# A change to a kernel

A Trainium2 kernel in Tile for eight cores. Each change is traced through the code before it is run; then its result is given, and at the end why.

## The inputs

From the reference program:

~~~python
kernel_name = 'mk_conv_seq_d1_conv_nhwc96_fe286c'
_drawn_inputs = setup_float32
def setup_float32(seed: int = 0):
    np.random.seed(seed)
    _w = jnp.asarray
    def _rec_inputs():
        import jax
        import jax.numpy as jnp
        _gk = jax.random.key(0)
        x = -9.26e-05 + 0.9999 * jax.random.normal(jax.random.fold_in(_gk, 1), (8, 512, 96, 96), jnp.float32)
        return x
    x = _rec_inputs()
    def _L0_conv_setup():
        import jax, jax.numpy as jnp
        import numpy as np
        B, C, H, W = (8, 512, 96, 96)
        CQ = C // 8
        NEG = jnp.float32(1e+30)
        ks = jax.random.split(jax.random.key(0), 8)
        s = 0.05
        return {'x': jax.random.normal(ks[0], (B, C, H, W), jnp.float32), 'Wq': jax.random.normal(ks[1], (CQ, C), jnp.float32) * s, 'bq': jnp.zeros((CQ,), jnp.float32), 'Wk': jax.random.normal(ks[2], (CQ, C), jnp.float32) * s, 'bk': jnp.zeros((CQ,), jnp.float32), 'Wv': jax.random.normal(ks[3], (C, C), jnp.float32) * s, 'bv': jnp.zeros((C,), jnp.float32), 'gamma': jnp.full((1,), 0.1, jnp.float32)}
    _L0_conv_all = _L0_conv_setup()
    _L0_conv_in = {k: v for k, v in _L0_conv_all.items() if k in ('Wq', 'bq', 'Wk', 'bk', 'Wv', 'bv', 'gamma', )}
    del _L0_conv_all
    return {
        "x": x,
        "L0_conv_Wq": _L0_conv_in["Wq"],
        "L0_conv_bq": _L0_conv_in["bq"],
        "L0_conv_Wk": _L0_conv_in["Wk"],
        "L0_conv_bk": _L0_conv_in["bk"],
        "L0_conv_Wv": _L0_conv_in["Wv"],
        "L0_conv_bv": _L0_conv_in["bv"],
        "L0_conv_gamma": _L0_conv_in["gamma"],
    }
def setup_float32(seed=0):
    import zlib
    import numpy as np
    out = dict(_drawn_inputs(seed))
    spreads = {'L0_conv_bq': (0.0, 0.321), 'L0_conv_bk': (0.0, 0.8), 'L0_conv_bv': (0.0, 0.8)}
    factors = {}
    for name, (base, spread) in spreads.items():
        noise = np.random.default_rng([zlib.crc32(name.encode()), seed]).standard_normal(out[name].shape)
        drawn = base * np.exp(spread * noise) if base else spread * noise
        out[name] = jnp.asarray(drawn.astype(out[name].dtype))
    for name, factor in factors.items():
        out[name] = (out[name] * factor).astype(out[name].dtype)
    return out
def setup_inputs():
    return {k: jnp.asarray(v).astype(jnp.bfloat16) for k, v in setup_float32(0).items()}
~~~

## The kernel

This version passes the check below.

~~~python
import concourse.bass as bass
from concourse import mybir
from concourse.libnrt import (
    PhysicalAddress,
    get_dma_mask_from_physical,
    logical_to_physical_core_id,
)
from concourse.masks import make_identity
BF = mybir.dt.bfloat16
F32 = mybir.dt.float32
ACT = mybir.ActivationFunctionType
ALU = mybir.AluOpType
AX = mybir.AxisListType
C = 512
H = 96
HW = H * H
P = 128
KC = C // P
R8 = 8
NBLK = H // R8
RING = 6
PIECE = 4
LOOKAHEAD = 3
def input_shard_spec():
    return {"x": (("core_a", "core_b", "hbm"), None, None, None)}
class Funnel:
    def __init__(self, tc, cc, ring):
        self.tc, self.cc, self.ring = tc, cc, ring
        self.recv = cc.sems[: len(ring)]
        self.credit = cc.sems[len(ring) : 2 * len(ring)]
    def send(self, k, total_rounds, src):
        tc, cc = self.tc, self.cc
        nb = len(self.ring)
        s = k % nb
        buf = self.ring[s]
        ahead = k + LOOKAHEAD
        if nb <= ahead < total_rounds:
            a = ahead % nb
            for arm in tc.SwitchCoreId([mybir.EngineType.Pool], n=128):
                if arm.logical % 8 == 0:
                    if ahead >= 2 * nb:
                        cc.wait_inc(self.credit[a], 2, block_collective=True)
                    cc.remote_sem_update_broadcast(self.credit[a], release=[self.ring[a][:]])
        for arm in tc.SwitchCoreId([mybir.EngineType.Pool], n=128):
            rank = arm.logical % 8
            base = arm.logical - rank
            phys = [logical_to_physical_core_id(base + r, arm.node_id_4) for r in range(8)]
            masks = {r: get_dma_mask_from_physical(phys[r], phys[0]) for r in range(1, 8)}
            if rank == 0:
                if k == 0:
                    cc.wait_entry_barrier(synchronizes=[b[:] for b in self.ring])
                if k == total_rounds - 1:
                    for a in range(nb):
                        cc.wait_inc(self.credit[a], 2, block_collective=True)
                total = sum(bin(m).count("1") for m in masks.values())
                cc.wait_inc(self.recv[s], total, acquire=[buf[:]])
            else:
                pa = PhysicalAddress.from_phys(phys[0], node_id=arm.node_id_4)
                if k >= nb:
                    cc.wait_inc(self.credit[s], 2, block_collective=True)
                cc.remote_dma(
                    buf[:, rank - 1, :],
                    src,
                    remote_sem=self.recv[s],
                    pid=pa.pnc,
                    routing_id=pa.rid,
                    dma_engine_mask=masks[rank],
                )
        return buf
class Pinned:
    def __init__(self, tc, engine):
        self._tc, self._engine, self.pin = tc, engine, True
    def __getattr__(self, name):
        call = getattr(self._engine, name)
        def pinned(*args, **kwargs):
            ins = call(*args, **kwargs)
            return self._tc.keep_in_program_order(ins) if self.pin else ins
        return pinned
def kernel(tc, ins, outs):
    nc = tc.nc
    out = outs[0]
    x_in = ins["x"]
    is0 = nc.partition_id() == 0
    B8 = R8 * H
    pe, act, dve, pool = (Pinned(tc, e) for e in (nc.tensor, nc.scalar, nc.vector, nc.gpsimd))
    with (
        tc.sbuf_pool(name="main", bufs=1) as mp,
        tc.sbuf_pool(name="vt", bufs=3) as vtp,
        tc.sbuf_pool(name="stage", bufs=2) as stp,
        tc.psum_pool(name="psB", bufs=2) as psB,
    ):
        x = [mp.tile([P, HW], BF, name=f"x{k}") for k in range(KC)]
        eH = mp.tile([H, HW], BF, name="eH")
        eW = mp.tile([H, HW], BF, name="eW")
        vcolA = mp.tile([P, HW], BF, name="vcolA")
        slots = [mp.tile([P, B8], BF, name=f"vrow{i}") for i in range(NBLK)]
        wvT = mp.tile([P, KC, C], BF, name="wvT")
        ident = mp.tile([P, P], BF, name="ident")
        gbv = mp.tile([P, KC], F32, name="gbv")
        fW = mp.tile([H, H], BF, name="fW")
        idh = ident[0:H, 0:H]
        banks, turn = [], [0]
        def psa(i=None):
            if not banks:
                return psA.tile([P, 2, 512], F32, name="a")
            if i is None:
                i = turn[0] % 3
                turn[0] += 1
            return banks[i]
        def psb(dt=BF):
            return psB.tile([P, 512 if dt == F32 else 1024], dt, name="b")
        def two(ap):
            return ap.rearrange("p (b x) -> p b x", b=2)
        def four(ap):
            return ap.rearrange("p (b r w) -> p b r w", b=2, r=4)
        def blk(t, i):
            return t[:, i * B8 : (i + 1) * B8]
        def pblk(ps, n=P):
            return ps[0:n, :, 0 : 4 * H]
        def pblk4(ps, n=P):
            return pblk(ps, n).rearrange("p b (r w) -> p b r w", r=4)
        def psub(ps, j, n=P):
            return ps[0:n, j // 4, (j % 4) * H : (j % 4 + 1) * H]
        def colview(t, h0, n, np_=P):
            return t[0:np_, :].rearrange("p (w h) -> p h w", h=H)[:, h0 : h0 + n, :]
        def bc8(ap):
            return ap.unsqueeze(2).to_broadcast([H, R8, H])
        def v_matmul(c, i, bank=None):
            ps = psa(bank)
            for b in range(2):
                t0 = (i * 2 + b) * 4 * H
                for k in range(KC):
                    pe.matmul(ps[:, b, 0 : 4 * H], wvT[:, k, c * P : (c + 1) * P], x[k][:, t0 : t0 + 4 * H], start=k == 0, stop=k == KC - 1)
            return ps
        def v_col(i, vcol, ps):
            act.copy(colview(vcol, i * R8, R8).rearrange("p (b r) w -> p b r w", b=2), pblk4(ps))
        def v_row(slot, ps):
            dve.tensor_copy(out=two(slot[:]), in_=pblk(ps))
        def transpose_rows(v):
            tp = psb()
            for j in range(R8):
                pe.transpose(tp[0:H, j * P : (j + 1) * P], v[:, j * H : (j + 1) * H], ident[:])
            return tp
        def rows_evac(tp, vt=None):
            vt = vtp.tile([H, R8, P], BF, name="vt") if vt is None else vt
            act.copy(vt[:].rearrange("p r c -> p (r c)"), tp[0:H, :])
            return vt
        def direct_rows(c, i):
            ps = psa()
            for j in range(R8):
                t0 = (i * R8 + j) * H
                for k in range(KC):
                    pe.matmul(ps[0:H, j // 4, (j % 4) * P : (j % 4 + 1) * P], x[k][:, t0 : t0 + H], wvT[:, k, c * P : (c + 1) * P], start=k == 0, stop=k == KC - 1)
            return ps
        def direct_evac(ps):
            vt = vtp.tile([H, R8, P], BF, name="vt")
            act.copy(vt[:].rearrange("p (b r) c -> p b (r c)", b=2), ps[0:H])
            return vt
        def apply(vt, e, i, base=None, bank=None):
            ps = psa(bank)
            for b in range(2):
                if base is not None:
                    pe.matmul(ps[:, b, 0 : 4 * H], ident[:], base[:, b * 4 : b * 4 + 4, :], start=True, stop=False)
                for r in range(4):
                    j = b * 4 + r
                    col = i * R8 + j
                    first = base is None
                    pe.matmul(psub(ps, j), vt[:, j, :], e[:, col * H : (col + 1) * H], start=first, stop=first or r == 3)
            return ps
        def x_cols(c, i):
            return x[c][:].rearrange("p (h w) -> p w h", h=H)[:, i * R8 : (i + 1) * R8, :]
        def h_add(c, i, vcol, ps):
            dve.scalar_tensor_tensor(
                four(blk(vcol, i)), pblk4(ps), gbv[:, c : c + 1], x_cols(c, i).rearrange("p (b r) h -> p b r h", b=2), ALU.add, ALU.add
            )
        def h_bias(c, i, vcol, ps):
            act.activation(two(blk(vcol, i)), pblk(ps), ACT.Identity, bias=gbv[:, c : c + 1])
        def transpose_e(e, i):
            tp = psb()
            for j in range(R8):
                pe.transpose(tp[0:H, j * H : (j + 1) * H], e[:, (i * R8 + j) * H : (i * R8 + j + 1) * H], idh)
            return tp
        def e_evac(e, i, tp):
            act.copy(blk(e, i), tp[0:H, 0:B8])
        def w_scale(i, engine=dve):
            e3 = blk(eW, i).rearrange("p (r w) -> p r w", r=R8)
            engine.tensor_tensor(e3, e3, bc8(fW[:, i * R8 : (i + 1) * R8]), ALU.mult)
        def subtract(ps, nm):
            for b in range(2):
                pe.matmul(
                    ps[0:H, b, 0 : 4 * H], idh, nm[:, b * 4 : b * 4 + 4].unsqueeze(2).to_broadcast([H, 4, H]), start=False, stop=True, skip_group_check=True
                )
        with tc.sbuf_pool(name="ph1", bufs=1) as p1, tc.psum_pool(name="psF", bufs=1) as psF:
            banks += [psF.tile([P, 2, 512], F32, name=f"a{i}") for i in range(3)]
            QC = p1.tile([P, HW], BF, name="QC")
            KN = p1.tile([P, HW], BF, name="KN")
            QB = [p1.tile([P, B8], BF, name=f"QB{i}") for i in range(3)]
            wqkT = p1.tile([P, KC, P], BF, name="wqkT")
            identf = p1.tile([H, H], F32, name="identf")
            mask4 = p1.tile([H, 4 * H], BF, name="mask4")
            b16 = p1.tile([P, 1], BF, name="b16")
            bqk = p1.tile([P, 1], F32, name="bqk")
            g16 = p1.tile([P, 1], BF, name="g16")
            gam = p1.tile([P, 1], F32, name="gam")
            warm = p1.tile([P, 1], F32, name="warm")
            bv16 = p1.tile([P, KC], BF, name="bv16")
            nmW = p1.tile([H, H], BF, name="nmW")
            nmWT = p1.tile([H, H], BF, name="nmWT")
            sW = p1.tile([H, H], F32, name="sW")
            sWT = p1.tile([H, H], F32, name="sWT")
            nmH = p1.tile([H, H], BF, name="nmH")
            nm = p1.tile([H, H], BF, name="nm")
            dW = p1.tile([H, H], F32, name="dW")
            wW = p1.tile([H, H], F32, name="wW")
            sH = p1.tile([H, H], F32, name="sH")
            rS = p1.tile([H, H], F32, name="rS")
            fWT = p1.tile([H, H], BF, name="fWT")
            wtree = eH[:].bitcast(F32).rearrange("p (r w) -> p r w", w=48)
            vtx = p1.tile([H, R8, P], BF, name="vtx")
            make_identity(nc, ident[:])
            nc.vector.memset(warm[:], 0.0)
            nc.scalar.activation(warm[:], warm[:], ACT.Exp)
            wqk_nat = vcolA[:, 0:C]
            wv_nat = vcolA[:, C : C + KC * C].rearrange("p (o c) -> p o c", o=KC)
            nc.scalar.dma_start(out=wqk_nat[0:64, :], in_=ins["L0_conv_Wq"][:, :])
            nc.scalar.dma_start(out=wqk_nat[64:128, :], in_=ins["L0_conv_Wk"][:, :])
            for h0, h1 in ((0, 8), (8, 16), (16, 24), (24, 32), (32, 48), (48, 64), (64, 80), (80, 96)):
                for k in range(KC):
                    nc.sync.dma_start(
                        out=x[k][:, h0 * H : h1 * H], in_=x_in[0, k * P : (k + 1) * P, h0:h1].rearrange("c h w -> c (h w)")
                    )
            with nc.allow_non_contiguous_dma(reason="small per-partition vectors"):
                nc.scalar.dma_start(out=b16[0:64, :], in_=ins["L0_conv_bq"][:].unsqueeze(1))
                nc.scalar.dma_start(out=b16[64:128, :], in_=ins["L0_conv_bk"][:].unsqueeze(1))
                nc.scalar.dma_start(out=wv_nat, in_=ins["L0_conv_Wv"][:, :].rearrange("(o p) c -> p o c", p=P))
                nc.scalar.dma_start(out=g16[:], in_=ins["L0_conv_gamma"][:].unsqueeze(0).to_broadcast([P, 1]))
                nc.scalar.dma_start(out=bv16[:], in_=ins["L0_conv_bv"][:].rearrange("(k p) -> p k", p=P))
            t = psb()
            for k in range(KC):
                nc.tensor.transpose(t[:, k * P : (k + 1) * P], wqk_nat[:, k * P : (k + 1) * P], ident[:])
            for q in QB:
                dve.memset(q[64:128, :].bitcast(F32), 0.0)
            dve.tensor_copy(out=wqkT[:], in_=t[:, 0 : KC * P].rearrange("p (k c) -> p k c", k=KC))
            dve.memset(KN[64:128, 0 : 4 * B8].bitcast(F32), 0.0)
            dve.tensor_copy(out=bqk[:], in_=b16[:])
            nc.gpsimd.memset(KN[64:128, 4 * B8 : HW].bitcast(F32), 0.0)
            nc.gpsimd.memset(QC[64:128, :].bitcast(F32), 0.0)
            def gamma_setup():
                dve.tensor_copy(out=gam[:], in_=g16[:])
                dve.tensor_scalar(gbv[:], bv16[:], gam[:, 0:1], None, ALU.mult)
            def wv_setup():
                for k in range(KC):
                    t = psb()
                    for o in range(KC):
                        pe.transpose(t[:, o * P : (o + 1) * P], wv_nat[:, o, k * P : (k + 1) * P], ident[:])
                    if k % 2:
                        dve.tensor_scalar(wvT[:, k, :], t[:, 0:C], gam[:, 0:1], None, ALU.mult)
                    else:
                        act.activation(wvT[:, k, :], t[:, 0:C], ACT.Copy, scale=gam[:, 0:1])
                dve.tensor_copy(out=identf[:], in_=idh)
                for r in range(4):
                    dve.tensor_scalar(mask4[:, r * H : (r + 1) * H], idh, -1e30, None, ALU.mult)
            def cols(i):
                return slice(i * R8, (i + 1) * R8)
            def rows3(e, i):
                return blk(e, i).rearrange("p (r w) -> p r w", r=R8)
            def qk(i):
                ps = psa()
                for b in range(2):
                    t0 = (i * 2 + b) * 4 * H
                    for k in range(KC):
                        pe.matmul(ps[:, b, 0 : 4 * H], wqkT[:, k, :], x[k][:, t0 : t0 + 4 * H], start=k == 0, stop=k == KC - 1)
                return ps
            def qk_evac(i, ps):
                q = QB[i % 3]
                act.activation(two(q[0:64, :]), ps[0:64, :, 0 : 4 * H], ACT.Identity, bias=bqk[0:64, 0:1])
                dve.tensor_scalar(two(blk(KN, i)[0:64]), ps[64:128, :, 0 : 4 * H], bqk[64:128, 0:1], None, ALU.add)
            def q_col(i):
                q = QB[i % 3][0:64, :]
                if i < NBLK - 2:
                    pool.tensor_copy(
                        out=QC[0:64, :].rearrange("p (w h) -> p w h", h=H)[:, :, i * R8 : (i + 1) * R8], in_=q.rearrange("p (h w) -> p w h", h=R8)
                    )
                else:
                    dve.tensor_copy(out=colview(QC, i * R8, R8, 64), in_=q.rearrange("p (h w) -> p h w", h=R8))
            def e_row(i):
                ps = psa()
                for j in range(R8):
                    pe.matmul(psub(ps, j, H), QB[i % 3][:, j * H : (j + 1) * H], KN[:, (i * R8 + j) * H : (i * R8 + j + 1) * H], start=j % 4 == 0, stop=j % 4 == 3)
                dve.tensor_reduce(nmW[:, cols(i)].rearrange("p (b r) -> p b r", b=2), pblk4(ps, H), AX.X, ALU.max, negate=True)
                top = nmW[:, cols(i)].rearrange("p (b r) -> p b r", b=2).unsqueeze(3).to_broadcast([H, 2, 4, H])
                dve.tensor_tensor(pblk4(ps, H), pblk4(ps, H), top, ALU.add)
                return ps
            def e_row_exp(i, ps):
                act.activation(two(blk(eW, i)), pblk(ps, H), ACT.Exp)
                e3 = rows3(eW, i)
                t = wtree[:, cols(i), :]
                pool.tensor_tensor(t, e3[:, :, 0:48], e3[:, :, 48:96], ALU.add)
                pool.tensor_tensor(t[:, :, 0:24], t[:, :, 0:24], t[:, :, 24:48], ALU.add)
                pool.tensor_tensor(t[:, :, 0:12], t[:, :, 0:12], t[:, :, 12:24], ALU.add)
            def e_row_sum(i):
                s = slice(i * 4 * R8, (i + 1) * 4 * R8)
                dve.tensor_reduce(sW[:, s], wtree[:, s, 0:12], AX.X, ALU.add)
            vq = list(range(NBLK))
            vpend = []
            def v0_mm(bank=None):
                i = vq.pop(0)
                if bank is not None:
                    vpend.append((i, v_matmul(0, i, bank)))
                    return
                halves = [psb(F32) for b in range(2)]
                for b, ps in enumerate(halves):
                    t0 = (i * 2 + b) * 4 * H
                    for k in range(KC):
                        pe.matmul(ps[:, 0 : 4 * H], wvT[:, k, 0:P], x[k][:, t0 : t0 + 4 * H], start=k == 0, stop=k == KC - 1)
                vpend.append((i, halves))
            def v0_evac():
                while vpend:
                    i, ps = vpend.pop(0)
                    if not isinstance(ps, list):
                        v_col(i, vcolA, ps)
                        act.copy(two(slots[i][:]), pblk(ps))
                        continue
                    for b, half in enumerate(ps):
                        act.copy(colview(vcolA, i * R8 + b * 4, 4), half[:, 0 : 4 * H].rearrange("p (r w) -> p r w", r=4))
                        act.copy(slots[i][:, b * 4 * H : (b + 1) * 4 * H], half[:, 0 : 4 * H])
            def h_energy(i):
                ps = psa(i % 2)
                kc = KN[:].rearrange("p (g w) -> p w g", w=H)
                for b in range(2):
                    pe.matmul(ps[0:H, b, 0 : 4 * H], idh, mask4[:], start=True, stop=False)
                    for r in range(4):
                        w = i * R8 + b * 4 + r
                        pe.matmul(ps[0:H, b, r * H : (r + 1) * H], QC[:, w * H : (w + 1) * H], kc[:, w, :], start=False, stop=r == 3)
                return ps
            energy = {}
            for i in range(NBLK + 2):
                ep = e_row(i - 2) if i >= 2 else None
                qp = qk(i) if i < NBLK else None
                v0_evac()
                if qp is not None:
                    qk_evac(i, qp)
                if i == NBLK:
                    v0_mm()
                if i == NBLK + 1:
                    energy = {0: h_energy(0), 1: h_energy(1)}
                if ep is not None:
                    e_row_exp(i - 2, ep)
                if i == 0:
                    gamma_setup()
                if i == 1:
                    wv_setup()
                if 0 <= i - 1 < NBLK:
                    q_col(i - 1)
                if 2 <= i < NBLK:
                    v0_mm()
                if i in (9, 13):
                    e_row_sum(0 if i == 9 else 1)
            def h_exp(i, ps):
                s = cols(i)
                subtract(ps, nm[:, s])
                act.activation(wW[:, s], dW[:, s], ACT.Exp)
                act.activation(two(blk(eH, i)), pblk(ps, H), ACT.Exp)
            def h_rows(i):
                vts[i] = rows_evac(transpose_rows(blk(vcolA, i)), vtx if i % 4 == 3 else None)
            def w_sums():
                e_row_sum(2)
                tp = psb(F32)
                pe.transpose(tp[0:H, 0:H], sW[:], identf[:])
                dve.tensor_copy(out=sWT[:], in_=tp[0:H, 0:H])
            def h_stats(i, ps, j):
                if i is not None:
                    s = cols(i)
                    dve.tensor_reduce(nmH[:, s].rearrange("p (b r) -> p b r", b=2), pblk4(ps, H), AX.X, ALU.max, negate=True)
                if i == 0:
                    tp = psb()
                    pe.transpose(tp[0:H, 0:H], nmW[:], idh)
                    dve.tensor_copy(out=nmWT[:], in_=tp[0:H, 0:H])
                if j >= 0:
                    t = cols(j)
                if j >= 1:
                    dve.tensor_tensor(rS[:, t], sWT[:, t], wW[:, t], ALU.mult)
                if i is not None:
                    dve.tensor_tensor(nm[:, s], nmH[:, s], nmWT[:, s], ALU.min)
                if j >= 0:
                    dve.tensor_reduce(sH[:, t], rows3(eH, j), AX.X, ALU.add)
                if i is not None:
                    dve.tensor_tensor(dW[:, s], nm[:, s], nmWT[:, s], ALU.subtract)
                if i == 1:
                    h_exp(1, ps)
                    w_sums()
                    dve.tensor_tensor(rS[:, t], sWT[:, t], wW[:, t], ALU.mult)
                if j >= 0:
                    dve.tensor_tensor(rS[:, t], rS[:, t], sH[:, t], ALU.add)
                    dve.reciprocal(rS[:, t], rS[:, t])
            def h_scale(j, engine):
                t = cols(j)
                e3 = rows3(eH, j)
                pool.tensor_tensor(fWT[:, t], wW[:, t], rS[:, t], ALU.mult)
                engine.tensor_tensor(e3, e3, bc8(rS[:, t]), ALU.mult)
            vts, outs_ps = {}, {}
            def by_act(i):
                return i % 2 == 0 and i < NBLK - 3
            def h_finish(i):
                (h_bias if by_act(i) else h_add)(0, i, vcolA, outs_ps.pop(i))
            def h_apply(i, bank=2):
                outs_ps[i] = apply(vts.pop(i), eH, i, x_cols(0, i) if by_act(i) else None, bank)
            n = NBLK
            tps = {}
            for i in range(NBLK):
                ps = energy.pop(i)
                if i >= 4:
                    h_apply(i - 4)
                if 1 <= i < NBLK - 1:
                    energy[i + 1] = h_energy(i + 1)
                h_stats(i, ps, i - 1)
                if i >= 1:
                    h_scale(i - 1, pool)
                if i - 3 in tps:
                    e_evac(eH, i - 3, tps.pop(i - 3))
                if i - 4 in outs_ps and by_act(i - 4):
                    h_finish(i - 4)
                if i != 1:
                    h_exp(i, ps)
                if i == 0:
                    v0_mm(2)
                if i == 1:
                    v0_evac()
                if i in (1, 2):
                    h_rows(i - 1)
                if i >= 2:
                    h_rows(i)
                if i >= 2:
                    tps[i - 2] = transpose_e(eH, i - 2)
                if i - 4 in outs_ps:
                    h_finish(i - 4)
            h_apply(n - 4, 0)
            h_stats(None, None, n - 1)
            e_evac(eH, n - 3, tps.pop(n - 3))
            h_apply(n - 3, 2)
            h_finish(n - 4)
            h_scale(n - 1, dve)
            e_evac(eH, n - 2, transpose_e(eH, n - 2))
            tp = psb()
            pe.transpose(tp[0:H, 0:H], fWT[:], idh)
            dve.tensor_copy(out=fW[:], in_=tp[0:H, 0:H])
            h_finish(n - 3)
            for i in range(3):
                w_scale(i, pool)
            e_evac(eH, n - 1, transpose_e(eH, n - 1))
            h_apply(n - 2, 1)
            vtw0 = rows_evac(transpose_rows(slots[0]))
            h_finish(n - 2)
            h_apply(n - 1, 0)
            e_evac(eW, 0, transpose_e(eW, 0))
            h_finish(n - 1)
            banks.clear()
        with tc.sbuf_pool(name="ph2", bufs=1, reuse_waits="tile") as p2, tc.psum_pool(name="psA", bufs=3, reuse_waits="tile") as psA:
            vcolB = p2.tile([P, HW], BF, name="vcolB")
            ring = [p2.tile([P, 7, PIECE * H], BF, name=f"ring{i}") for i in range(RING)]
            vcols = [vcolA, vcolB]
            with tc.collective(replica_groups=[list(range(8))], shared_outs=[b[:] for b in ring], sems=2 * RING) as cc:
                fn = Funnel(tc, cc, ring)
                held = {i: slots[i] for i in range(NBLK)}
                incol = {}
                free = []
                rounds = 0
                for c in range(KC):
                    vcol, ncol = vcols[c % 2], vcols[(c + 1) % 2]
                    order = [*incol, *held] + [i for i in range(NBLK) if i not in held and i not in incol]
                    vorder = [i for i in range(NBLK) if i not in incol.values()] + list(incol.values())
                    nheld, nincol, dead = {}, {}, []
                    work = []
                    hvt = {}
                    def v_step(i):
                        assert i not in incol.values()
                        ps = v_matmul(c + 1, i)
                        v_col(i, ncol, ps)
                        if free and (not dead or free[0][1] + 2 < rounds // 2):
                            nheld[i] = free.pop(0)[0]
                            v_row(nheld[i], ps)
                        elif dead:
                            nincol[i] = dead.pop(0)
                            dve.tensor_copy(out=colview(vcol, nincol[i] * R8, R8).rearrange("p (b r) w -> p b r w", b=2), in_=pblk4(ps))
                    def h_pre(i):
                        hvt[i] = rows_evac(transpose_rows(blk(ncol, i)))
                    def h_fin(i):
                        h_add(c + 1, i, ncol, apply(hvt.pop(i), eH, i))
                    if c + 1 < KC:
                        work += [(1.6, v_step, i) for i in vorder]
                        work += [(0.52, h_pre, 0)]
                        for i in range(NBLK):
                            if i + 1 < NBLK:
                                work += [(0.52, h_pre, i + 1)]
                            work += [(0.4, h_fin, i)]
                    total = sum(w[0] for w in work)
                    per = total / NBLK
                    done = 0.0
                    def advance(to):
                        nonlocal done
                        while work and done + work[0][0] / 2 <= to:
                            cost, f, i = work.pop(0)
                            f(i)
                            done += cost
                    def pre(i):
                        if i in incol:
                            rows = colview(ncol, incol.pop(i) * R8, R8)
                            tp = psb()
                            for j in range(R8):
                                pe.transpose(tp[0:H, j * P : (j + 1) * P], rows[:, j, :], ident[:])
                            return rows_evac(tp)
                        if i in held:
                            return rows_evac(transpose_rows(held[i]))
                        return direct_evac(direct_rows(c, i))
                    nxt = vtw0 if c == 0 else pre(order[0])
                    for n, i in enumerate(order):
                        vt = nxt
                        ps = apply(vt, eW, i)
                        dst = held[i] if i in held else stp.tile([P, B8], BF, name="stage")
                        dve.pin = c == 0 and n == 0
                        dve.tensor_tensor(four(dst[:]), pblk4(ps), colview(vcol, i * R8, R8).rearrange("p (b r) w -> p b r w", b=2), ALU.add)
                        cs = slice(c * P, (c + 1) * P)
                        nc.sync.dma_start(
                            cond=is0, cond_hint=True, out=out[0, cs, i * R8 : (i + 1) * R8].rearrange("c h w -> c (h w)"), in_=dst[:]
                        )
                        for p0 in range(0, R8, PIECE):
                            buf = fn.send(rounds, KC * H // PIECE, dst[:, p0 * H : (p0 + PIECE) * H])
                            rounds += 1
                            hs = slice(i * R8 + p0, i * R8 + p0 + PIECE)
                            nc.sync.dma_start(cond=is0, cond_hint=True, out=out[1:8, cs, hs].rearrange("b c h w -> c b (h w)"), in_=buf[:])
                        for e in (pe, act, dve):
                            e.pin = False
                        dead.append(i)
                        if i in held:
                            free.append((held[i], rounds // 2))
                        if n + 1 < NBLK:
                            if c == 0:
                                dve.pin = True
                                if 1 <= n < NBLK - 2:
                                    w_scale(order[n + 2])
                                dve.pin = False
                                e_evac(eW, order[n + 1], transpose_e(eW, order[n + 1]))
                            nxt = pre(order[n + 1])
                        advance(per * (n + 1))
                    advance(1e9)
                    held, incol = nheld, nincol
~~~

## The check

Each version is built for the chip and then run in the instruction-level simulator with its race detector on. The run must end, and the outputs must be finite and agree with the reference within bounds. A version can fail by a data race, a semaphore race, a deadlock, NaN or inf, wrong values, a read of memory that it has not written, or a refusal by the build. The simulator fills memory that was never written with NaN and refuses most reads of bytes that still belong to an earlier tile. Tile gives a tile its slot at its first write; tiles of one tag take their slots in the order in which the code first writes them, while other ready work may be reordered; a deadlock over slots is found when the kernel is built.

## Change 1, to the kernel above

~~~diff
--- before.py
+++ after.py
@@ -123,6 +123,8 @@
             return ps[0:n, j // 4, (j % 4) * H : (j % 4 + 1) * H]
         def colview(t, h0, n, np_=P):
             return t[0:np_, :].rearrange("p (w h) -> p h w", h=H)[:, h0 : h0 + n, :]
+        def inview(t, b):
+            return t[:, :].rearrange("p (w h) -> p w h", h=H)[:, :, b * R8 : (b + 1) * R8]
         def bc8(ap):
             return ap.unsqueeze(2).to_broadcast([H, R8, H])
         def v_matmul(c, i, bank=None):
@@ -481,7 +483,11 @@
                             v_row(nheld[i], ps)
                         elif dead:
                             nincol[i] = dead.pop(0)
-                            dve.tensor_copy(out=colview(vcol, nincol[i] * R8, R8).rearrange("p (b r) w -> p b r w", b=2), in_=pblk4(ps))
+                            into = inview(vcol, nincol[i])
+                            for b in range(2):
+                                dve.tensor_copy(
+                                    out=into[:, b * 4 * H // R8 : (b + 1) * 4 * H // R8, :], in_=ps[:, b, 0 : 4 * H].rearrange("p (q h) -> p q h", h=R8)
+                                )
                     def h_pre(i):
                         hvt[i] = rows_evac(transpose_rows(blk(ncol, i)))
                     def h_fin(i):
@@ -504,10 +510,10 @@
                             done += cost
                     def pre(i):
                         if i in incol:
-                            rows = colview(ncol, incol.pop(i) * R8, R8)
+                            rows = inview(ncol, incol.pop(i))
                             tp = psb()
                             for j in range(R8):
-                                pe.transpose(tp[0:H, j * P : (j + 1) * P], rows[:, j, :], ident[:])
+                                pe.transpose(tp[0:H, j * P : (j + 1) * P], rows[:, j * H // R8 : (j + 1) * H // R8, :], ident[:])
                             return rows_evac(tp)
                         if i in held:
                             return rows_evac(transpose_rows(held[i]))
~~~

### Trace

1. The diff, hunk by hunk.
- Hunk 1 adds `inview(t, b)`: `t` as `p w h`, all 96 w, h from `b * R8` to `(b + 1) * R8`; shape [128, 96, 8].
- Hunk 2, in `v_step`: the parking copy of a V block into a dead block of `vcol` becomes two DVE copies, one per PSUM bank of `ps`, each [128, 48, 8].
- Hunk 3, in `pre`: the eight PE transposes read [128, 12, 8] slices of `inview(ncol, ...)` instead of [128, 96] rows of `colview`. Output tile `tp` (tag b) is unchanged. No semaphore, pool or tag changes.

2. Which bytes does `inview` cover? The old `colview(vcol, 8*B, 8)` holds offsets w·96 + 8B + r, w 0..95, r 0..7. `inview(vcol, B)` holds q·96 + 8B + h with the same ranges. For B=0 both cover 0..7, 96..103, up to 9120..9127; for B=11 both end at 9120+95 = 9215, the last element. The footprint is identical and within HW = 9216.

3. Is the index multiplied by 8 twice or not at all? The old call passed `nincol[i] * R8` and `incol.pop(i) * R8`. The new calls pass the bare block and `inview` multiplies once. Block 5 gives 40..47 in both.

4. Slice arithmetic of the write. `b * 4 * H // R8` evaluates left to right: b=0 gives 0:48, b=1 gives 48:96. The source `ps[:, b, 0 : 4 * H]` has 384 elements, rearranged to 48 × 8. Shapes agree. The loop's `b` is local to `v_step` and does not disturb `inview`'s parameter.

5. Does the reader undo the new permutation? `v_matmul` puts row j, column w of the block at linear e = 96j + w, with bank e // 384. The write stores e at (e // 8)·96 + 8B + e % 8.
- j=0 reads q 0:12, so e 0..95.
- j=5 reads q 60:72, so e 480..575, which is row 5.
- j=7 reads q 84:96, so e 672..767.
Each slice walks q then h, hence e rises by one. Row 4 begins at q=48, exactly where bank 1's copy begins. Every transpose receives row j in w order, as `transpose_rows(held[i])` does.

6. Does another reader take parked blocks in the old layout? In the next channel block, parked data sits in `ncol`. `vorder` puts the blocks in `incol.values()` last and `v_step` asserts that its block has been popped; only then does `v_col` overwrite it. `h_pre` and `h_fin` follow all `v_step` entries in `work`. The sole reader is `pre`, which changed together with the writer.

7. Can the parking overwrite a block still needed by the output add? `dead.append(i)` follows the DVE add reading `colview(vcol, i * R8, R8)`. Both are tracked tile accesses on the same bytes, so Tile orders the later copies after the read, and orders the transposes after both copies. The extra copy adds one DVE instruction with no new wait on another engine's slot; `ps` is released after both, and nothing upstream of them needs that bank.

8. Operand legality. The DVE copy has one PSUM fp32 input and a bf16 SBUF output with 16-byte runs, which the Trainium skill allows: PSUM reads take any dtype at its alignment. Dim 0 remains the partition step.

9. Is a 3-D transposed operand acceptable? `pe.transpose` yields `in.T @ identity`, so [128, 12, 8] is the stationary side with 96 columns and steps 96 and 1. The Trainium skill's SBUF page says an operand is one start address and step/count pairs in a 4-D layout, so three dims fit. A fast weight load needs 128 weights and does not apply at 96. Existing matmuls take 3-D moving operands against 2-D outputs; that shows flattening for the moving side only. Whether the builder's transpose insists on a 2-D `in_` is decided in lines not printed.

10. Output side of the transposes: each writes [96, 128] bf16 at unit step, even length, starting at j·256 bytes, so pairs fill aligned words. Eight fill 2048 bytes, one bank, unchanged.

11. Weighing. Layout, footprint and ordering all agree, and no fault is certain on any schedule. The riskiest new access is the stationary read `rows[:, j * H // R8 : (j + 1) * H // R8, :]`; step 5 closes its values and step 9 its encoding, leaving only an unseen shape check in the builder. The forecast is a pass.

Verdict before the run: it passes the check (chance of passing: 84 in 100).

### Result

The version was refused by the build.

~~~text
AssertionError: matmul: the stationary operand (lhsT) lowers to [[9216, 128], [96, 12], [1, 8]], which must be a [K, M] pattern with exactly one free dimension (got 3 dims including the partition dim); slice or rearrange lhsT so its free dims merge (the compiler back end: "RHS AP can only have one free dimension")
~~~

## Why change 1 failed

Another version passed the same check. Against the failing version (the hunks that bear on the fault; 2 others are left out):

~~~diff
--- before.py
+++ after.py
@@ -123,8 +123,6 @@
             return ps[0:n, j // 4, (j % 4) * H : (j % 4 + 1) * H]
         def colview(t, h0, n, np_=P):
             return t[0:np_, :].rearrange("p (w h) -> p h w", h=H)[:, h0 : h0 + n, :]
-        def inview(t, b):
-            return t[:, :].rearrange("p (w h) -> p w h", h=H)[:, :, b * R8 : (b + 1) * R8]
         def bc8(ap):
             return ap.unsqueeze(2).to_broadcast([H, R8, H])
         def v_matmul(c, i, bank=None):
@@ -483,11 +481,7 @@
                             v_row(nheld[i], ps)
                         elif dead:
                             nincol[i] = dead.pop(0)
-                            into = inview(vcol, nincol[i])
-                            for b in range(2):
-                                dve.tensor_copy(
-                                    out=into[:, b * 4 * H // R8 : (b + 1) * 4 * H // R8, :], in_=ps[:, b, 0 : 4 * H].rearrange("p (q h) -> p q h", h=R8)
-                                )
+                            dve.tensor_copy(out=colview(vcol, nincol[i] * R8, R8).rearrange("p (b r) w -> p b r w", b=2), in_=pblk4(ps))
                     def h_pre(i):
                         hvt[i] = rows_evac(transpose_rows(blk(ncol, i)))
                     def h_fin(i):
@@ -510,11 +504,9 @@
                             done += cost
                     def pre(i):
                         if i in incol:
-                            rows = inview(ncol, incol.pop(i))
-                            tp = psb()
-                            for j in range(R8):
-                                pe.transpose(tp[0:H, j * P : (j + 1) * P], rows[:, j * H // R8 : (j + 1) * H // R8, :], ident[:])
-                            return rows_evac(tp)
+                            dsts[i] = stp.tile([P, B8], BF, name="stage")
+                            dve.tensor_copy(out=dsts[i][:].rearrange("p (r w) -> p r w", r=R8), in_=colview(ncol, incol.pop(i) * R8, R8))
+                            return rows_evac(transpose_rows(dsts[i]))
                         if i in held:
                             return rows_evac(transpose_rows(held[i]))
                         return direct_evac(direct_rows(c, i))
~~~

The fault is in `pre`: `pe.transpose(tp[0:H, j * P : (j + 1) * P], rows[:, j * H // R8 : (j + 1) * H // R8, :], ident[:])`. `inview`, called there on `ncol`, rearranges the tile as `p w h` and keeps 8 of every 96 h, so one slice is [128, 12, 8] with steps 9216, 96 and 1. Merging the two free dims would need an outer step of 8 × 1 = 8; it is 96, so they stay two. The transpose passes its data as the stationary operand `lhsT`, and the builder allows that exactly one free dimension. The message prints this very pattern, `[[9216, 128], [96, 12], [1, 8]]`, and counts 3 dims. The rule comes from the message.

The kernel before the change read `colview(...)[:, j, :]`, which is 96 elements at step 96: one free dim, strided but legal.

The repair drops `inview`, restores the `colview` parking copy, and has DVE copy the parked block into a `stage` tile. `transpose_rows(dsts[i])` then reads 96 contiguous elements per row. No stationary operand with two free dims remains, so the fault is cured, not masked. The lines that define `dsts` and use it later are in the hunks left out.

On a chip. The build refuses this version, so no program exists and nothing reaches a chip.

The trace in hindsight. Step 9 went wrong. It formed the right operand, "the stationary side with 96 columns and steps 96 and 1", then took the general 4-D layout of the SBUF page as enough: "so three dims fit". That layout is the encoding's room, not a permission for every operand. The step itself noted that the 3-D operands of passing matmuls stand on the moving side only, yet left the stationary side open and step 11 forecast a pass. Step 11's "no fault is certain on any schedule" and its claim that step 9 closes the encoding are false for the same reason: the build refuses this operand whatever the schedule.

The printed code hinted at the rule: every `lhsT` and every transposed input, such as `v[:, j * H : (j + 1) * H]`, `QC[:, w * H : (w + 1) * H]` and the old `rows[:, j, :]`, has one free dim, while among the matmul inputs broadcasts and strided multi-dim views appear only on the moving side. That pattern is a hint, not a statement of the rule; no quoted skill page gives it.

Steps 2 to 6 recount correctly: the footprint, the 48 × 8 halves and rows 0, 5 and 7 agree. Whether the values would come out right is not run.

To carry over. When a change gives a matmul's stationary operand, or a PE transpose's input, a new view, write out its steps and counts and check that the free dims merge into one; a 4-D operand layout does not settle this.
